# A change to a kernel

A Trainium2 kernel in Tile for eight cores. Each change is traced through the code before it is run; then its result is given, and at the end why.

## The inputs

From the reference program:

~~~python
kernel_name = 'mk_decoder_postln_d1_seqx_r8_bc095a'
~~~

The reference program's inputs, by name, type and shape, before any split over the cores:

~~~text
x: bfloat16 [8, 128, 256]
ctx_512: bfloat16 [8, 128, 64]
L0_attn_in_proj_w: bfloat16 [1024, 256]
L0_attn_conv_w: bfloat16 [512, 4]
L0_attn_x_proj_w: bfloat16 [160, 512]
L0_attn_dt_proj_w: bfloat16 [512, 128]
L0_attn_dt_proj_b: bfloat16 [512]
L0_attn_A_log: bfloat16 [512, 16]
L0_attn_D: bfloat16 [512]
L0_attn_out_proj_w: bfloat16 [256, 512]
L0_xattn_Wq: bfloat16 [2048, 256]
L0_xattn_w_kc_q: bfloat16 [16, 128, 192]
L0_xattn_w_kc_kv: bfloat16 [16, 128, 64]
L0_xattn_W_qr: bfloat16 [16, 192, 64]
L0_xattn_W_kr: bfloat16 [16, 64, 64]
L0_xattn_Wo: bfloat16 [256, 2048]
L0_ffn_w_up: bfloat16 [512, 256]
L0_ffn_w_down: bfloat16 [256, 512]
~~~

## The kernel

This version passes the check below.

~~~python
import ml_dtypes
import numpy as np
import concourse.bass as bass
from concourse import mybir
F32 = mybir.dt.float32
BF = mybir.dt.bfloat16
AF = mybir.ActivationFunctionType
OP = mybir.AluOpType
AX = mybir.AxisListType
bf16 = ml_dtypes.bfloat16
ALL8 = ("core_a", "core_b", "hbm")
EPS = 1e-5
MAGIC = 12582912.0
def input_shard_spec():
    return {
        "x": (None, ALL8, None),
        "L0_xattn_Wq": (ALL8, None),
        "L0_xattn_w_kc_q": (ALL8, None, None),
        "L0_xattn_w_kc_kv": (ALL8, None, None),
        "L0_xattn_W_qr": (ALL8, None, None),
        "L0_xattn_W_kr": (ALL8, None, None),
        "L0_xattn_Wo": (None, ALL8),
    }
def _rope(length, dim):
    inv = 1.0 / 10000.0 ** (np.arange(0, dim, 2, dtype=np.float32) / dim)
    f = np.arange(length, dtype=np.float32)[:, None] * inv[None, :]
    return np.repeat(np.sin(f), 2, axis=-1), np.repeat(np.cos(f), 2, axis=-1)
def _consts():
    ident = np.eye(128, dtype=np.float32)
    h = np.array([[1.0]])
    while h.shape[0] < 512:
        h = np.block([[h, h], [h, -h]])
    had = h.reshape(4, 128, 512).transpose(1, 0, 2)
    selc = np.zeros((16, 16, 128), np.float32)
    for n in range(16):
        selc[n, n] = 1.0
    selm = np.zeros((128, 8, 128), np.float32)
    for g in range(2):
        for l in range(8):
            selm[64 * g + l, l] = 1.0
    s, c = _rope(128, 192)
    lo = np.concatenate([np.arange(96), np.arange(32)])
    mid = np.arange(32, 96)
    own = [lo, lo + 96, np.concatenate([mid, mid + 96])]
    swp = [lo + 96, lo, np.concatenate([mid + 96, mid])]
    sgn = [np.ones(128), -np.ones(128), np.concatenate([np.ones(64), -np.ones(64)])]
    tabq = np.zeros((8, 128, 2, 3, 8, 16), np.float32)
    for r in range(8):
        sb, cb = s[16 * r:16 * r + 16], c[16 * r:16 * r + 16]
        for k in range(3):
            tabq[r, :, 0, k] = cb[:, own[k]].T[:, None, :]
            tabq[r, :, 1, k] = (sgn[k][None, :] * sb[:, swp[k]]).T[:, None, :]
    s, c = _rope(128, 64)
    sk = s.copy()
    sk[:, :32] = -s[:, :32]
    tabk = np.stack([c, sk], axis=1)
    return (ident.astype(bf16), had.astype(bf16), selc.astype(bf16), selm.astype(bf16),
            tabq.reshape(8 * 128, 768).astype(bf16), tabk.astype(bf16))
def kernel(tc, ins, outs):
    nc = tc.nc
    V, S, G, T = nc.vector, nc.scalar, nc.gpsimd, nc.tensor
    out = outs[0]
    x, ctx = ins["x"], ins["ctx_512"]
    c_ident, c_had, c_selc, c_selm, c_tabq, c_tabk = _consts()
    d_ident = nc.inline_tensor(c_ident, name="c_ident")
    d_had = nc.inline_tensor(c_had, name="c_had")
    d_selc = nc.inline_tensor(c_selc, name="c_selc")
    d_selm = nc.inline_tensor(c_selm, name="c_selm")
    d_tabq = nc.inline_tensor(c_tabq, name="c_tabq")
    d_tabk = nc.inline_tensor(c_tabk, name="c_tabk")
    with tc.sbuf_pool(name="w", bufs=1) as W, tc.sbuf_pool(name="s3", bufs=3) as S3, \
            tc.psum_pool(name="pm", bufs=6) as PM, tc.psum_pool(name="py", bufs=1) as PY, \
            tc.psum_pool(name="pb", bufs=1) as PB:
        def sb(name, shape, dt=BF, tag=None):
            return W.tile(shape, dt, name=name, tag=tag or name)
        def bank(dt=F32):
            return PM.tile([128, 512 if dt == F32 else 1024], dt, name="bank", tag="bank")
        def bgbank(dt=F32):
            return PB.tile([128, 512 if dt == F32 else 1024], dt, name="bgbank", tag="bgbank")
        wz = sb("wz", [128, 512])
        V.memset(wz[:], 0.0)
        xt = sb("xt", [128, 256])
        nc.sync.dma_start(xt[:], x[:, :, :].rearrange("l b d -> (l b) d"))
        ident = sb("ident", [128, 128])
        nc.scalar.dma_start(ident[:], d_ident[:, :])
        win = sb("win", [128, 8, 256])
        win_src = ins["L0_attn_in_proj_w"][:, :].rearrange("(c p) d -> p c d", p=128)
        nc.sync.dma_start(win[:, 0:4, :], win_src[:, 0:4, :])
        convw = sb("convw", [128, 4, 4])
        nc.scalar.dma_start(convw[:], ins["L0_attn_conv_w"][:, :].rearrange("(c p) k -> p c k", p=128))
        alog = sb("alog", [128, 4, 16])
        nc.scalar.dma_start(alog[:], ins["L0_attn_A_log"][:, :].rearrange("(c p) n -> p c n", p=128))
        nc.sync.dma_start(win[:, 4:8, :], win_src[:, 4:8, :])
        wx = sb("wx", [128, 512])
        nc.sync.dma_start(wx[:], ins["L0_attn_x_proj_w"][0:128, :])
        wdt = sb("wdt", [128, 4, 128])
        nc.sync.dma_start(wdt[:], ins["L0_attn_dt_proj_w"][:, :].rearrange("(c p) r -> p c r", p=128))
        biasw = sb("biasw", [128, 512])
        V.memset(biasw[:], 0.0)
        wxb = sb("wxb", [32, 512])
        nc.sync.dma_start(wxb[:], ins["L0_attn_x_proj_w"][128:160, :])
        nc.sync.dma_start(biasw[0:1, :], ins["L0_attn_dt_proj_b"][:].unsqueeze(0))
        wqr = sb("wqr", [96, 2, 2, 64])
        for hf in range(2):
            nc.sync.dma_start(wqr[:, hf], ins["L0_xattn_W_qr"][:, 96 * hf:96 * hf + 96, :].rearrange("g q r -> q g r"))
        wkr = sb("wkr", [64, 2, 64])
        nc.sync.dma_start(wkr[:], ins["L0_xattn_W_kr"][:, :, :].rearrange("g d r -> d g r"))
        wo = sb("wo", [128, 2, 256])
        nc.sync.dma_start(wo[:], ins["L0_xattn_Wo"][:, :].rearrange("(t p) k -> p t k", p=128))
        wq = sb("wq", [128, 2, 256])
        nc.sync.dma_start(wq[:], ins["L0_xattn_Wq"][:, :].rearrange("(g k) d -> k g d", g=2))
        wkq = sb("wkq", [128, 2, 192])
        nc.sync.dma_start(wkq[:], ins["L0_xattn_w_kc_q"][:, :, :].rearrange("g k q -> k g q"))
        wkv = sb("wkv", [128, 2, 64])
        nc.sync.dma_start(wkv[:], ins["L0_xattn_w_kc_kv"][:, :, :].rearrange("g k q -> k g q"))
        dvec = sb("dvec", [128, 4])
        nc.sync.dma_start(dvec[:], ins["L0_attn_D"][:].rearrange("(c p) -> p c", p=128))
        selc = sb("selc", [16, 16, 128])
        nc.sync.dma_start(selc[:], d_selc[:, :, :])
        wout = sb("wout", [128, 2, 512])
        nc.sync.dma_start(wout[:], ins["L0_attn_out_proj_w"][:, :].rearrange("(t p) d -> p t d", p=128))
        ctxt = sb("ctxt", [128, 8, 64])
        nc.sync.dma_start(ctxt[:], ctx[:, :, :].rearrange("l k d -> k l d"))
        tabk = sb("tabk", [128, 2, 64])
        nc.sync.dma_start(tabk[:], d_tabk[:, :, :])
        wup = sb("wup", [128, 4, 256])
        nc.sync.dma_start(wup[:], ins["L0_ffn_w_up"][:, :].rearrange("(t p) d -> p t d", p=128))
        wdn = sb("wdn", [128, 2, 512])
        nc.sync.dma_start(wdn[:], ins["L0_ffn_w_down"][:, :].rearrange("(t p) d -> p t d", p=128))
        tabq = sb("tabq", [128, 2, 384])
        pid = nc.sync.partition_id()
        nc.sync.dma_start(tabq[:].rearrange("p a c -> p (a c)"), d_tabq[bass.ds(pid * 128, 128), :])
        selm = sb("selm", [128, 8, 128])
        nc.sync.dma_start(selm[:], d_selm[:, :, :])
        had = sb("had", [128, 4, 512])
        nc.sync.dma_start(had[:], d_had[:, :, :])
        def warm(n, w=512, front=False):
            ps = PY.tile([128, 512], F32, name="psY", tag="psY") if front else bgbank()
            for _ in range(n):
                T.matmul(ps[:, 0:w], wz[:, 0:128], wz[:, 0:w], start=True, stop=True)
        def tpose(src, nblk, n=128, ps=None, o=0):
            ps = ps or bank(BF)
            for t in range(nblk):
                T.transpose(ps[:, o + t * n:o + t * n + n], src[:, t * 128:t * 128 + 128], ident[:])
            return ps
        def flat(t):
            return t.rearrange("p a b -> p (a b)")
        ET = mybir.EngineType
        order = tc.manual_schedule(engines={ET.PE, ET.DVE, ET.Activation, ET.Pool})
        order.__enter__()
        dum = sb("dum", [128, 1], F32)
        xpad = sb("xpad", [128, 4, 176])
        V.memset(xpad[:, :, 0:48], 0.0)
        xpal = sb("xpal", [128, 4, 176])
        V.memset(xpal[:, :, 0:48], 0.0)
        ones = sb("ones", [128, 128])
        V.memset(ones[:], 1.0)
        mhalf = sb("mhalf", [128, 1], F32)
        G.memset(mhalf[:], -0.5)
        onesf = sb("onesf", [128, 128], F32)
        G.memset(onesf[:], 1.0)
        magic = sb("magic", [128, 1], F32)
        G.memset(magic[:], MAGIC)
        qr0 = sb("qr0", [128, 2, 128])
        qr1 = sb("qr1", [128, 3, 64])
        krb = sb("krb", [128, 128])
        nm = [sb("nm%d" % lh, [128, 128]) for lh in range(2)]
        for t in (qr0, qr1, krb, nm[0], nm[1]):
            G.memset(t[:], 0.0)
        kv1 = sb("kv1", [128, 8, 80])
        G.memset(kv1[:, :, 64:80], 1.0)
        warm(7, front=True)
        aexp = sb("aexp", [128, 64], F32)
        xT = sb("xT", [128, 2, 128])
        winT = sb("winT", [128, 2, 2, 512])
        def win_transposed(half, t, e):
            ps = bank(BF)
            for c in range(4):
                T.transpose(ps[:, c * 128:c * 128 + 128], win[:, half * 4 + c, t * 128:t * 128 + 128], ident[:])
            if e is V:
                V.tensor_copy(winT[:, half, t], ps[:, 0:512])
            else:
                S.copy(winT[:, half, t], ps[:, 0:512])
        def in_proj(half):
            ps = bank()
            for c in range(4):
                for t in range(2):
                    T.matmul(ps[:, c * 128:c * 128 + 128], winT[:, half, t, c * 128:c * 128 + 128], xT[:, t, :],
                             start=(t == 0), stop=(t == 1))
            return ps
        cdiag = sb("cdiag", [128, 4, 4, 128])
        def conv_diag(e, c):
            e.tensor_tensor(cdiag[:, c], ident[:].unsqueeze(1).to_broadcast([128, 4, 128]),
                            convw[:, c, :].unsqueeze(2).to_broadcast([128, 4, 128]), OP.mult)
        adiag = sb("adiag", [128, 4, 16, 128])
        def a_diag(e, idx):
            for i in idx:
                e.tensor_scalar(adiag[:, i // 16, i % 16, :], ident[:], aexp[:, i:i + 1], -1.0, OP.mult, OP.mult)
        ps = tpose(xt, 2)
        V.tensor_copy(flat(xT[:]), ps[:, 0:256])
        for t in range(2):
            win_transposed(0, t, V if t == 0 else S)
        warm(2, front=True)
        S.activation(aexp[:], flat(alog[:]), AF.Exp)
        conv_diag(G, 3)
        conv_diag(V, 0)
        conv_diag(V, 1)
        a_diag(G, range(1, 56, 2))
        psx = in_proj(0)
        pxin = psx[:].rearrange("p (c t) -> p c t", c=4)
        S.copy(xpad[:, :, 48:176], pxin)
        conv_diag(V, 2)
        V.tensor_tensor(xpal[:, :, 48:176], pxin, xpad[:, :, 48:176], OP.subtract)
        psxc = bank()
        def conv(i, src):
            for c in range(4):
                for k in range(4):
                    T.matmul(psxc[:, c * 128:c * 128 + 128], cdiag[:, c, k, :], src[:, c, k * 16:k * 16 + 128],
                             start=(k == 0 and i == 0 and c == 0), stop=(k == 3 and i == 1), skip_group_check=True)
        win_transposed(1, 0, S)
        S.activation(dum[:], mhalf[:], AF.Silu)
        conv(0, xpad)
        win_transposed(1, 1, V)
        conv(1, xpal)
        wxT = sb("wxT", [128, 4, 160])
        a_diag(V, range(0, 12, 2))
        ps = bank(BF)
        for c in range(4):
            T.transpose(ps[:, c * 160:c * 160 + 128], wx[:, c * 128:c * 128 + 128], ident[:])
            T.transpose(ps[:, c * 160 + 128:c * 160 + 160], wxb[:, c * 128:c * 128 + 128], ident[0:32, 0:32])
        V.tensor_copy(flat(wxT[:]), ps[:, 0:640])
        psz = in_proj(1)
        wdtT = sb("wdtT", [128, 512])
        ps = tpose(flat(wdt[:]), 4)
        u = sb("u", [128, 4, 128])
        uf = sb("uf", [128, 4, 128], F32)
        ul = sb("ul", [128, 4, 128])
        S.activation(flat(u[:]), psxc[:], AF.Silu)
        S.activation(flat(uf[:]), psxc[:], AF.Silu)
        V.tensor_tensor(ul[:], uf[:], u[:], OP.subtract)
        V.tensor_copy(wdtT[:], ps[:, 0:512])
        send = sb("send", [128, 1536])
        every = sb("every", [128, 8, 1536])
        foldT = sb("foldT", [128, 768])
        wk = wkq[:].rearrange("p g (h q) -> p g h q", h=2)
        def fold_q(t):
            ps = bgbank()
            lq = wq[:, :, t * 128:t * 128 + 128]
            T.matmul(ps[:, 0:256].rearrange("p (h q) -> p h q", h=2)[:, :, 0:96], lq[:, 0], wk[:, 0],
                     start=True, stop=True, skip_group_check=True)
            T.matmul(ps[:, 0:256].rearrange("p (h q) -> p h q", h=2)[:, :, 96:128], lq[:, 1], wk[:, 1, :, 0:32],
                     start=False, stop=True, skip_group_check=True)
            T.matmul(ps[:, 256:384].rearrange("p (h q) -> p h q", h=2), lq[:, 1], wk[:, 1, :, 32:96],
                     start=False, stop=True, skip_group_check=True)
            return ps
        zs = sb("zs", [128, 4, 128])
        S.activation(flat(zs[:]), psz[:], AF.Silu)
        S.activation(dum[:], mhalf[:], AF.Softplus)
        psr = bank()
        psdt = bank()
        psbc = bank()
        for c in range(4):
            T.matmul(psr[:, 0:128], wxT[:, c, 0:128], u[:, c, :], start=(c == 0), stop=False)
        for c in range(4):
            T.matmul(psdt[:, c * 128:c * 128 + 128], biasw[:, c * 128:c * 128 + 128], ones[:], start=(c == 0), stop=False,
                     skip_group_check=True)
        for c in range(4):
            T.matmul(psbc[:, 0:16], u[:, c, :], wxT[:, c, 128:144], start=(c == 0), stop=(c == 3))
        for c in range(4):
            T.matmul(psr[:, 0:128], wxT[:, c, 0:128], ul[:, c, :], start=False, stop=(c == 3))
        for j in (1, 0):
            for i, src in enumerate((u, ul)):
                for c in range(4):
                    T.matmul(psbc[0:16, 128 + 128 * j:256 + 128 * j], wxT[:, c, 128 + 16 * j:144 + 16 * j], src[:, c, :],
                             start=(c == 0 and i == 0), stop=(c == 3 and i == 1))
        dtr = sb("dtr", [128, 128])
        V.tensor_copy(dtr[:], psr[:, 0:128])
        dtl = sb("dtl", [128, 128])
        V.tensor_tensor(dtl[:], psr[:, 0:128], dtr[:], OP.subtract)
        delta = sb("delta", [128, 4, 128])
        for i, src in enumerate((dtr, dtl)):
            for c in range(4):
                T.matmul(psdt[:, c * 128:c * 128 + 128], wdtT[:, c * 128:c * 128 + 128], src[:], start=False, stop=(i == 1),
                         skip_group_check=True)
        a_diag(V, range(12, 16, 2))
        cT = sb("cT", [16, 128])
        V.tensor_copy(cT[:], psbc[0:16, 256:384])
        btok = sb("btok", [128, 16])
        V.tensor_copy(btok[:], psbc[:, 0:16])
        bdiag = sb("bdiag", [128, 8, 16, 16])
        def b_diag(e, l):
            e.tensor_tensor(bdiag[:, l], btok[:].unsqueeze(2).to_broadcast([128, 16, 16]),
                            ident[:, l * 16:l * 16 + 16].unsqueeze(1).to_broadcast([128, 16, 16]), OP.mult)
        b_diag(V, 0)
        S.activation(flat(delta[:]), psdt[:], AF.Softplus)
        S.activation(dum[:], mhalf[:], AF.Exp)
        a_diag(V, range(16, 22, 2))
        du = sb("du", [128, 4, 128])
        V.tensor_tensor(du[:], delta[:], u[:], OP.mult)
        bcr = sb("bcr", [16, 256], F32)
        bcT = sb("bcT", [16, 128], F32)
        psft = PY.tile([128, 1024], BF, name="psYb", tag="psY")
        for hf in range(2):
            T.transpose(psft[:, hf * 96:hf * 96 + 96], wqr[:, hf].rearrange("q g r -> q (g r)"), ident[0:96, 0:96])
        T.transpose(psft[:, 192:256], wkr[:].rearrange("d g r -> d (g r)"), ident[0:64, 0:64])
        for g in range(2):
            for t in range(2):
                T.transpose(psft[:, 256 + g * 256 + t * 128:256 + g * 256 + t * 128 + 128],
                            wo[:, t, g * 128:g * 128 + 128], ident[:])
        cb = sb("cb", [128, 8, 16, 16])
        def c_bcast(q, e, ps):
            for j in range(4):
                T.matmul(ps[:, j * 128:j * 128 + 128], selc[:, q * 4 + j, :], cT[:], start=True, stop=True)
            dst = cb[:, :, q * 4:q * 4 + 4, :].rearrange("p l n b -> p n l b")
            src = ps[:].rearrange("p (n l b) -> p n l b", n=4, l=8)
            if e is S:
                S.copy(dst, src)
            else:
                V.tensor_copy(dst, src)
        LH = ((1, 4), (4, 8))
        dA = [[sb("dA%d%d" % (p, i), [128, b - a, 2, 16, 16]) for i, (a, b) in enumerate(LH)] for p in range(2)]
        def decay(i, k, ps=None):
            l0, l1 = LH[i]
            nt = 16 * (l1 - l0)
            p, c, q = k // 4, (k // 2) % 2, k % 2
            ps = ps or bank()
            for j in range(8):
                T.matmul(ps[:, j * nt:j * nt + nt], adiag[:, 2 * p + c, 8 * q + j, :],
                         delta[:, 2 * p + c, 16 * l0:16 * l1], start=True, stop=True)
            S.activation(dA[p][i][:, :, c, 8 * q:8 * q + 8, :].rearrange("p l n b -> p n l b"),
                         ps[:, 0:8 * nt].rearrange("p (n l b) -> p n l b", n=8, l=l1 - l0), AF.Exp)
        def pybank():
            return PY.tile([128, 512], F32, name="psY", tag="psY")
        YG = ((1, 3), (3, 5), (5, 7), (7, 8))
        pcs = [sb("pc%d" % i, [128, 4, 16, b - a, 16]) for i, (a, b) in enumerate(YG)]
        hps = [[None] * 8, [None] * 8]
        hsb = [[None] * 8, [None] * 8]
        prs = [[None] * 8, [None] * 8]
        duT = sb("duT", [128, 512])
        def dbu(p, l):
            ps = bank()
            for c in range(2):
                T.matmul(ps[:, c * 256:c * 256 + 256], duT[:, (2 * p + c) * 128:(2 * p + c) * 128 + 128],
                         bdiag[:, l].rearrange("p n b -> p (n b)"), start=(c == 0), stop=(l == 0 and c == 1),
                         skip_group_check=True)
            hps[p][l] = ps
        def carry(p, l):
            T.matmul(hps[p][l][:], ident[:], prs[p][l][:], start=False, stop=True, skip_group_check=True)
        def evac(p, l):
            h = S3.tile([128, 512], BF, name="h", tag="h%d" % p)
            S.copy(h[:], hps[p][l][:])
            hsb[p][l] = h
        def product(p, l):
            i = 0 if l < LH[0][1] else 1
            pr = S3.tile([128, 512], BF, name="pr", tag="pr%d" % p)
            src = hsb[p][l - 1] or hps[p][l - 1]
            V.tensor_tensor(pr[:], dA[p][i][:, l - LH[i][0]].rearrange("p c n b -> p (c n b)"), src[:], OP.mult)
            prs[p][l] = pr
        def ymul(p, l):
            yi = [k for k, (a, b) in enumerate(YG) if a <= l < b][0]
            for c in range(2):
                e = V if p == 0 or l >= 6 else G
                e.tensor_tensor(pcs[yi][:, 2 * p + c, :, l - YG[yi][0], :],
                                prs[p][l][:, c * 256:c * 256 + 256].rearrange("p (n b) -> p n b", n=16),
                                cb[:, l], OP.mult)
        def ysum(yi, ns):
            a, b = YG[yi]
            for n in ns:
                T.matmul(psY[:, :, a * 16:b * 16], ident[:], pcs[yi][:, :, n].rearrange("p c l b -> p c (l b)"),
                         start=(yi == 0 and n == 0), stop=(yi == 3 and n == 15), skip_group_check=True)
        ddiag = sb("ddiag", [128, 4, 128])
        dcb = sb("dcb", [128, 4, 128])
        woutT = sb("woutT", [128, 4, 256])
        wsum = sb("wsum", [128, 2], F32)
        wscr = sb("wscr", [128, 1024])
        kvc = sb("kvc", [128, 8, 64])
        kvs = sb("kvs", [128, 8, 64])
        def fold_m():
            ps = bgbank()
            qr1f = flat(qr1[:])
            for k, lhs in enumerate((qr0[:, 0], qr0[:, 1], qr1f[:, 0:128], qr1f[:, 64:192])):
                T.matmul(ps[:, k * 128:k * 128 + 128], lhs, krb[:], start=True, stop=True)
            S.copy(send[:, 768:1280], ps[:])
        def fold_v():
            ps = bgbank()
            for g in range(2):
                T.matmul(ps[64 * g:64 * g + 64, 0:256], wkv[:, g, :], foldT[:, g * 256 + 256:g * 256 + 512], start=True, stop=True)
            S.copy(send[:, 1280:1536], ps[:, 0:256])
        def fold_qs(t):
            ps = fold_q(t)
            S.copy(send[:, t * 384:t * 384 + 384], ps[:, 0:384])
        for k in range(2):
            decay(0, k)
        psd = tpose(flat(du[:]), 4)
        V.tensor_copy(duT[:], psd[:, 0:512])
        a_diag(V, range(22, 32, 2))
        for k in (2, 3):
            decay(0, k)
        S.copy(bcr[:], psbc[0:16, 128:384])
        dbu(0, 0)
        b_diag(G, 1)
        b_diag(G, 2)
        a_diag(V, range(32, 48, 2))
        decay(0, 4)
        decay(0, 5)
        product(0, 1)
        a_diag(V, range(48, 56, 2))
        a_diag(V, range(56, 64))
        decay(0, 6)
        decay(0, 7)
        dbu(1, 0)
        dbu(0, 1)
        carry(0, 1)
        S.copy(foldT[:], psft[:, 0:768])
        pq = foldT[:, 0:192].rearrange("p (h q) -> p h q", h=2)
        G.tensor_copy(qr0[0:64, :, 0:96], pq[0:64])
        G.tensor_copy(qr0[64:128, :, 96:128], pq[64:128, :, 0:32])
        G.tensor_copy(qr1[64:128, 0:2, :], pq[64:128, :, 32:96])
        G.tensor_copy(qr1[64:128, 2, :], pq[64:128, 0, 32:96])
        for g in range(2):
            G.tensor_copy(krb[64 * g:64 * g + 64, 64 * g:64 * g + 64], foldT[64 * g:64 * g + 64, 192:256])
        c_bcast(0, S, bgbank())
        product(1, 1)
        c_bcast(1, V, bgbank())
        dbu(1, 1)
        carry(1, 1)
        c_bcast(2, S, bank())
        c_bcast(3, V, bank())
        product(0, 2)
        for l in range(3, 7):
            b_diag(G, l)
        dbu(0, 2)
        carry(0, 2)
        dbu(1, 2)
        product(1, 2)
        carry(1, 2)
        ymul(0, 1)
        ymul(1, 1)
        decay(1, 0, bgbank())
        decay(1, 1, pybank())
        product(0, 3)
        decay(1, 2)
        dbu(0, 3)
        carry(0, 3)
        product(1, 3)
        decay(1, 3)
        dbu(1, 3)
        carry(1, 3)
        ymul(0, 2)
        ymul(1, 2)
        decay(1, 4, bgbank())
        decay(1, 5, pybank())
        decay(1, 6, bgbank())
        decay(1, 7)
        product(0, 4)
        dbu(0, 4)
        carry(0, 4)
        product(1, 4)
        dbu(1, 4)
        carry(1, 4)
        ymul(0, 3)
        fold_m()
        G.tensor_tensor(bcT[:], bcr[:, 0:128], bcr[:, 128:256], OP.mult)
        fold_v()
        fold_qs(0)
        fold_qs(1)
        ymul(1, 3)
        psY = PY.tile([128, 4, 128], F32, name="psY", tag="psY")
        ysum(0, range(0, 8))
        product(0, 5)
        dbu(0, 5)
        carry(0, 5)
        evac(0, 5)
        product(1, 5)
        dbu(1, 5)
        carry(1, 5)
        ymul(0, 4)
        ysum(0, range(8, 16))
        fold_gather = tc.collective(replica_groups=[list(range(8))], shared_outs=[every[:]], sems=1)
        cc = fold_gather.__enter__()
        (recv,) = cc.sems
        cc.remote_dma_broadcast_einops(every[:], send[:], remote_sem=recv, repeat="R p f -> S p R f")
        ymul(1, 4)
        product(0, 6)
        dbu(0, 6)
        carry(0, 6)
        evac(0, 6)
        product(1, 6)
        dbu(1, 6)
        carry(1, 6)
        ymul(0, 5)
        ymul(1, 5)
        G.tensor_tensor(ddiag[:], ident[:].unsqueeze(1).to_broadcast([128, 4, 128]),
                        dvec[:].unsqueeze(2).to_broadcast([128, 4, 128]), OP.mult)
        pscb = bgbank()
        T.matmul(pscb[:, 0:128], onesf[0:16, :], bcT[:], start=True, stop=True)
        product(0, 7)
        product(1, 7)
        ymul(0, 6)
        ymul(1, 6)
        ymul(0, 7)
        ymul(1, 7)
        V.tensor_tensor(dcb[:], du[:], pscb[:, 0:128].unsqueeze(1).to_broadcast([128, 4, 128]), OP.mult)
        ysum(1, range(16))
        for t in range(2):
            ps = bgbank(BF) if t else bank(BF)
            for c in range(4):
                T.transpose(ps[:, c * 128:c * 128 + 128], wout[:, t, c * 128:c * 128 + 128], ident[:])
            S.copy(woutT[:, :, t * 128:t * 128 + 128], ps[:, 0:512].rearrange("p (c k) -> p c k", c=4))
        S.activation(wscr[:], flat(wup[:]), AF.Abs, accum_out=wsum[:, 0:1])
        S.activation(wscr[:], flat(wdn[:]), AF.Abs, accum_out=wsum[:, 1:2])
        G.tensor_tensor(kvc[:], ctxt[:], tabk[:, 0:1, :].to_broadcast([128, 8, 64]), OP.mult)
        G.tensor_tensor(kvs[:, :, 0:32], ctxt[:, :, 32:64], tabk[:, 1:2, 0:32].to_broadcast([128, 8, 32]), OP.mult)
        G.tensor_tensor(kvs[:, :, 32:64], ctxt[:, :, 0:32], tabk[:, 1:2, 32:64].to_broadcast([128, 8, 32]), OP.mult)
        G.tensor_tensor(kv1[:, :, 0:64], kvc[:], kvs[:], OP.add)
        cc.wait_inc(recv, 16, acquire=[every[:]])
        fold_gather.__exit__(None, None, None)
        for c in range(4):
            T.matmul(psY[:, c, :], ddiag[:, c, :], u[:, c, :], start=False, stop=False, skip_group_check=True)
        T.matmul(flat(psY[:]), ident[:], flat(dcb[:]), start=False, stop=False, skip_group_check=True)
        ysum(2, range(16))
        ysum(3, range(16))
        yg = sb("yg", [128, 4, 128])
        for k in range(2):
            V.tensor_tensor(yg[:, 2 * k:2 * k + 2], psY[:, 2 * k:2 * k + 2], zs[:, 2 * k:2 * k + 2], OP.mult)
        def layernorm(src, dst, name):
            st = sb(name + "st", [128, 6], F32)
            mv = sb(name + "mv", [128, 2], F32)
            V.bn_stats(st[:], src)
            V.bn_aggr(mv[:], st[:])
            ve = sb(name + "ve", [128, 1], F32)
            rstd = sb(name + "rs", [128, 1], F32)
            V.tensor_scalar(ve[:], mv[:, 1:2], EPS, None, OP.add)
            G.tensor_tensor(rstd[:], ve[:], mhalf[:], OP.pow)
            V.tensor_scalar(dst, src, mv[:, 0:1], rstd[:], OP.subtract, OP.mult)
        pso = bank()
        T.matmul(pso[:, 0:256], ident[:], xt[:], start=True, stop=False)
        for c in range(4):
            T.matmul(pso[:, 0:256], yg[:, c, :], woutT[:, c, :], start=False, stop=(c == 3))
        kvT = sb("kvT", [128, 8, 128])
        for lh in range(2):
            ps = bank(BF)
            for j in range(4):
                for g in range(2):
                    T.transpose(ps[64 * g:64 * g + 64, j * 128:j * 128 + 128], kv1[:, lh * 4 + j, 0:64], ident[:])
            S.copy(flat(kvT[:, lh * 4:lh * 4 + 4]), ps[:, 0:512])
        pss = bank()
        T.matmul(pss[:, 0:2], onesf[:], wsum[:], start=True, stop=True)
        warm(3)
        x1 = sb("x1", [128, 256])
        layernorm(pso[:, 0:256], x1[:], "l1")
        ps = tpose(x1, 2)
        x1T = sb("x1T", [128, 2, 128])
        V.tensor_copy(flat(x1T[:]), ps[:, 0:256])
        wsc = sb("wsc", [128, 2], F32)
        V.tensor_scalar(wsc[:], pss[:, 0:2], 1.0 / 131072.0, EPS, OP.mult, OP.max)
        thr = sb("thr", [128, 2], F32)
        nthr = sb("nthr", [128, 2], F32)
        V.tensor_scalar(thr[:], wsc[:], 0.5, None, OP.mult)
        V.tensor_scalar(nthr[:], wsc[:], -0.5, None, OP.mult)
        tern = []
        for i, w in enumerate((wup, wdn)):
            wf = flat(w[:])
            qa = sb("qa%d" % i, [128, 1024])
            qb = sb("qb%d" % i, [128, 1024], tag="qbt")
            G.tensor_scalar(qa[:], wf, thr[:, i:i + 1], None, OP.is_gt)
            G.tensor_scalar(qb[:], wf, nthr[:, i:i + 1], None, OP.is_lt)
            G.tensor_tensor(qa[:], qa[:], qb[:], OP.subtract)
            tern.append(qa)
        qkvT = sb("qkvT", [128, 8, 8, 16])
        qcs = [None] * 8
        psks = [None, None]
        def q_big(r):
            ps = bank()
            for k in range(3):
                for t in range(2):
                    T.matmul(ps[:, k * 128:k * 128 + 128], every[:, r, t * 384 + k * 128:t * 384 + k * 128 + 128],
                             x1T[:, t, :], start=(t == 0), stop=(t == 1))
            qb = S3.tile([128, 384], BF, name="qb")
            S.copy(qb[:], ps[:, 0:384])
            qc = S3.tile([128, 384], BF, name="qc")
            V.tensor_tensor(qc[:], qb[:], tabq[:, 0], OP.mult)
            qs = S3.tile([128, 384], BF, name="qs")
            V.tensor_tensor(qs[:], qb[:], tabq[:, 1], OP.mult)
            qcs[r] = (qc, qs)
        def q_key(r):
            half, hp = r // 4, r % 4
            if hp == 0:
                psks[half] = PY.tile([128, 512], F32, name="psY", tag="psY") if half == 0 else bgbank()
            qc, qs = qcs[r]
            terms = ((qc, 0, 0), (qc, 1, 1), (qc, 2, 2), (qs, 0, 1), (qs, 1, 0), (qs, 2, 3))
            for i, (src, k, m) in enumerate(terms):
                T.matmul(psks[half][:, hp * 128:hp * 128 + 128], every[:, r, 768 + m * 128:768 + m * 128 + 128],
                         src[:, k * 128:k * 128 + 128], start=(i == 0), stop=(i == 5))
            if hp == 3:
                S.copy(qkvT[:, :, half * 4:half * 4 + 4, :].rearrange("p l a b -> p a l b"),
                       psks[half][:].rearrange("p (a l b) -> p a l b", a=4, l=8))
        q_big(0)
        q_big(1)
        for r in range(8):
            if r + 2 < 8:
                q_big(r + 2)
            q_key(r)
        nmT = [sb("nmT%d" % lh, [128, 128]) for lh in range(2)]
        def row_scores(lh):
            pr2 = [bank(), bank()]
            for j in range(4):
                l = lh * 4 + j
                for g in range(2):
                    T.matmul(pr2[g][:, j * 128:j * 128 + 128], qkvT[64 * g:64 * g + 64, l].rearrange("p a b -> p (a b)"),
                             kvT[64 * g:64 * g + 64, l, :], start=True, stop=True)
            return pr2
        def row_max(lh, g, ps):
            V.tensor_reduce(nm[lh][:, 64 * g + lh * 4:64 * g + lh * 4 + 4], ps[:].rearrange("p (l k) -> p l k", l=4),
                            AX.X, OP.max, negate=True)
        def key_scores(lh):
            pr2 = [bank(), bank()]
            for j in range(4):
                l = lh * 4 + j
                for g in range(2):
                    T.matmul(pr2[g][:, j * 128:j * 128 + 128], kvT[64 * g:64 * g + 64, l, :],
                             qkvT[64 * g:64 * g + 64, l].rearrange("p a b -> p (a b)"), start=(j == 0), stop=False,
                             skip_group_check=True)
            return pr2
        def less_max(lh, pr2):
            for j in range(4):
                l = lh * 4 + j
                for g in range(2):
                    T.matmul(pr2[g][:, j * 128:j * 128 + 128], selm[64 * g:64 * g + 64, l, :], nmT[lh][64 * g:64 * g + 64, :],
                             start=False, stop=True, skip_group_check=True)
            for g in range(2):
                S.activation(flat(pT[:, g, lh * 4:lh * 4 + 4, :]), pr2[g][:], AF.Exp)
        pT = sb("pT", [128, 2, 8, 128], tag="pc0")
        rows = [row_scores(0), row_scores(1)]
        keys = [key_scores(0)]
        row_max(0, 0, rows[0][0])
        row_max(0, 1, rows[0][1])
        row_max(1, 0, rows[1][0])
        keys.append(key_scores(1))
        ps = tpose(nm[0], 1, ps=bgbank(BF))
        V.tensor_copy(nmT[0][:], ps[:, 0:128])
        row_max(1, 1, rows[1][1])
        less_max(0, keys[0])
        ps = tpose(nm[1], 1, ps=PY.tile([128, 1024], BF, name="psYb", tag="psY"))
        V.tensor_copy(nmT[1][:], ps[:, 0:128])
        less_max(1, keys[1])
        ctxr = sb("ctxr", [128, 8, 2, 64], tag="pc3")
        rsum = sb("rsum", [128, 4, 4], F32)
        ctxn = sb("ctxn", [128, 8, 8, 16], tag="pc2")
        pvs = []
        def ctx_norm(i):
            V.tensor_tensor(ctxr[:, (i // 2) * 4:(i // 2) * 4 + 4, i % 2, :], pvs[i][:, :, 0:64],
                            rsum[:, i, :].unsqueeze(2).to_broadcast([128, 4, 64]), OP.mult)
        def ctx_t(lh):
            ps = bgbank(BF)
            for j in range(4):
                T.transpose(ps[:, j * 128:j * 128 + 128], ctxr[:, lh * 4 + j].rearrange("p g d -> p (g d)"), ident[:])
            dst = ctxn[:, :, lh * 4:lh * 4 + 4, :].rearrange("p a l b -> p l a b")
            src = ps[:, 0:512].rearrange("p (l a b) -> p l a b", l=4, a=8)
            if lh:
                V.tensor_copy(dst, src)
            else:
                S.copy(dst, src)
        for i in range(4):
            ps = bank()
            pv = ps[:, 0:260].rearrange("p (l k) -> p l k", l=4)
            for j in range(4):
                l = (i // 2) * 4 + j
                T.matmul(pv[:, j, :], pT[:, i % 2, l, :], kv1[:, l, 0:65], start=True, stop=True)
            pvs.append(pv)
            warm(1, front=True)
            V.reciprocal(rsum[:, i, :], pv[:, :, 64])
            if i == 3:
                ctx_t(0)
            ctx_norm(i)
        ctx_t(1)
        pso = bank()
        T.matmul(pso[:, 0:256], ident[:], x1[:], start=True, stop=False)
        for r in range(8):
            T.matmul(pso[:, 0:256], ctxn[:, r].rearrange("p l b -> p (l b)"), every[:, r, 1280:1536], start=False, stop=(r == 7))
        wT = []
        for i in range(2):
            nt, nj = (4, 2) if i == 0 else (2, 4)
            wt = sb("wT%d" % i, [128, nj, nt * 128])
            ps = bank(BF)
            for j in range(nj):
                for t in range(nt):
                    o = j * nt * 128 + t * 128
                    T.transpose(ps[:, o:o + 128], tern[i][:, t * nj * 128 + j * 128:t * nj * 128 + j * 128 + 128], ident[:])
            S.copy(flat(wt[:]), ps[:])
            wT.append(wt)
        wupT, wdnT = wT
        x2 = sb("x2", [128, 256])
        layernorm(pso[:, 0:256], x2[:], "l2")
        ps = tpose(x2, 2)
        x2T = sb("x2T", [128, 2, 128])
        V.tensor_copy(flat(x2T[:]), ps[:, 0:256])
        psf = bank()
        for j in range(2):
            T.matmul(psf[:, 0:256], x2T[:, j, :], had[:, j, 0:256], start=(j == 0), stop=(j == 1))
        warm(5)
        m1 = sb("m1", [128, 4], F32)
        V.tensor_reduce(m1[:, 0:1], psf[:, 0:256], AX.X, OP.max, apply_absolute_value=True)
        V.tensor_scalar(m1[:, 1:2], m1[:, 0:1], 16.0 * EPS, 1.0 / 127.0, OP.max, OP.mult)
        V.reciprocal(m1[:, 2:3], m1[:, 1:2])
        tq = sb("tq", [128, 256], F32)
        V.tensor_scalar(tq[:], psf[:, 0:256], m1[:, 2:3], MAGIC, OP.mult, OP.add)
        q1 = sb("q1", [128, 256])
        V.tensor_scalar(q1[:], tq[:], MAGIC, 127.0, OP.subtract, OP.min)
        cs = sb("cs", [128, 4], F32)
        G.tensor_scalar(cs[:, 0:1], m1[:, 1:2], wsc[:, 0:1], 1.0 / 16.0, OP.mult, OP.mult)
        G.tensor_tensor(cs[:, 1:2], cs[:, 0:1], cs[:, 0:1], OP.mult)
        G.tensor_scalar(cs[:, 2:3], cs[:, 1:2], 1.0 / float(np.sqrt(512.0)), None, OP.mult)
        G.tensor_scalar(cs[:, 3:4], cs[:, 2:3], 127.0, None, OP.mult)
        ps = tpose(q1, 2)
        q1T = sb("q1T", [128, 2, 128])
        V.tensor_scalar(flat(q1T[:]), ps[:, 0:256], -127.0, None, OP.max)
        rl = sb("rl", [128, 512], F32, tag="uf")
        r2 = sb("r2", [128, 4, 128])
        for k in range(2):
            psh = bank()
            for f in range(2):
                for j in range(2):
                    o = (2 * k + f) * 128
                    T.matmul(psh[:, f * 128:f * 128 + 128], wupT[:, j, o:o + 128], q1T[:, j, :], start=(j == 0), stop=(j == 1))
            S.activation(rl[:, 256 * k:256 * k + 256], psh[:, 0:256], AF.Relu)
            V.tensor_tensor(flat(r2[:, 2 * k:2 * k + 2]), rl[:, 256 * k:256 * k + 256], rl[:, 256 * k:256 * k + 256], OP.mult)
        warm(2)
        psy = [bank(), bank()]
        for f in range(4):
            for k in range(2):
                T.matmul(psy[k][:, 0:256], r2[:, f, :], had[:, f, 256 * k:256 * k + 256], start=(f == 0), stop=(f == 3))
        warm(6)
        mx = sb("mx", [128, 2], F32)
        for k in range(2):
            V.tensor_reduce(mx[:, k:k + 1], psy[k][:, 0:256], AX.X, OP.max, apply_absolute_value=True)
        mm = sb("mm", [128, 1], F32)
        V.tensor_tensor(mm[:], mx[:, 0:1], mx[:, 1:2], OP.max)
        me = sb("me", [128, 1], F32)
        V.tensor_scalar(me[:], mm[:], cs[:, 2:3], EPS, OP.mult, OP.max)
        mr = sb("mr", [128, 1], F32)
        V.reciprocal(mr[:], me[:])
        msc = sb("msc", [128, 1], F32)
        V.tensor_tensor(msc[:], mr[:], cs[:, 3:4], OP.mult)
        osc = sb("osc", [128, 1], F32)
        G.tensor_scalar(osc[:], me[:], wsc[:, 1:2], 1.0 / 127.0, OP.mult, OP.mult)
        ty = sb("ty", [128, 512], F32, tag="wscr")
        q2 = sb("q2", [128, 512])
        S.activation(ty[:, 256:512], psy[1][:, 0:256], AF.Identity, bias=magic[:], scale=msc[:])
        V.tensor_scalar(ty[:, 0:256], psy[0][:, 0:256], msc[:], MAGIC, OP.mult, OP.add)
        q2T = sb("q2T", [128, 4, 128])
        for k in range(2):
            V.tensor_scalar(q2[:, 256 * k:256 * k + 256], ty[:, 256 * k:256 * k + 256], MAGIC, 127.0, OP.subtract, OP.min)
        for k in range(2):
            ps = tpose(q2[:, 256 * k:256 * k + 256], 2)
            V.tensor_scalar(flat(q2T[:, 2 * k:2 * k + 2]), ps[:, 0:256], -127.0, None, OP.max)
        psd = bank()
        for f in range(4):
            T.matmul(psd[:, 0:256], q2T[:, f, :], wdnT[:, f, :], start=(f == 0), stop=(f == 3))
        x3 = sb("x3", [128, 256], F32)
        V.scalar_tensor_tensor(x3[:], psd[:, 0:256], osc[:], x2[:], OP.mult, OP.add)
        mine = sb("mine", [128, 256])
        layernorm(x3[:], mine[:], "l3")
        order.__exit__(None, None, None)
        gat = sb("gat", [64, 16, 256])
        with tc.collective(replica_groups=[list(range(8))], shared_outs=[gat[:]], sems=1) as cc:
            (recv,) = cc.sems
            cc.remote_dma_broadcast_einops(gat[:], mine[:], remote_sem=recv, repeat="R (l b) d -> S (l R) b d", sizes={"l": 8})
            cc.wait_inc(recv, 16, acquire=[gat[:]])
        flat_out = out[:, :, :].rearrange("l (r b) d -> (l r) b d", r=8)
        nc.sync.dma_start(flat_out[0:32], gat[0:32])
        nc.scalar.dma_start(flat_out[32:64], gat[32:64])
~~~

## The check

Each version is built for the chip and then run in the instruction-level simulator with its race detector on. The run must end, and the outputs must be finite and agree with the reference within bounds. A version can fail by a data race, a semaphore race, a deadlock, NaN or inf, wrong values, a read of memory that it has not written, or a refusal by the build. The simulator fills memory that was never written with NaN and refuses most reads of bytes that still belong to an earlier tile. Tile gives a tile its slot at its first write; tiles of one tag take their slots in the order in which the code first writes them, while other ready work may be reordered; a deadlock over slots is found when the kernel is built.

## Change 1, to the kernel above

~~~diff
--- before.py
+++ after.py
@@ -97,8 +97,9 @@
         nc.sync.dma_start(wdt[:], ins["L0_attn_dt_proj_w"][:, :].rearrange("(c p) r -> p c r", p=128))
         biasw = sb("biasw", [128, 512])
         V.memset(biasw[:], 0.0)
-        wxb = sb("wxb", [32, 512])
-        nc.sync.dma_start(wxb[:], ins["L0_attn_x_proj_w"][128:160, :])
+        wxb = sb("wxb", [128, 512])
+        V.memset(wxb[:], 0.0)
+        nc.sync.dma_start(wxb[0:32, :], ins["L0_attn_x_proj_w"][128:160, :])
         nc.sync.dma_start(biasw[0:1, :], ins["L0_attn_dt_proj_b"][:].unsqueeze(0))
         wqr = sb("wqr", [96, 2, 2, 64])
         for hf in range(2):
@@ -164,6 +165,8 @@
         qr0 = sb("qr0", [128, 2, 128])
         qr1 = sb("qr1", [128, 3, 64])
         krb = sb("krb", [128, 128])
+        nident = sb("nident", [128, 128])
+        G.tensor_scalar(nident[:], ident[:], -1.0, None, OP.mult)
         nm = [sb("nm%d" % lh, [128, 128]) for lh in range(2)]
         for t in (qr0, qr1, krb, nm[0], nm[1]):
             G.memset(t[:], 0.0)
@@ -181,11 +184,11 @@
                 V.tensor_copy(winT[:, half, t], ps[:, 0:512])
             else:
                 S.copy(winT[:, half, t], ps[:, 0:512])
-        def in_proj(half):
+        def in_proj(half, cs=range(4)):
             ps = bank()
-            for c in range(4):
+            for c in cs:
                 for t in range(2):
-                    T.matmul(ps[:, c * 128:c * 128 + 128], winT[:, half, t, c * 128:c * 128 + 128], xT[:, t, :],
+                    T.matmul(ps[:, (c - cs[0]) * 128:(c - cs[0]) * 128 + 128], winT[:, half, t, c * 128:c * 128 + 128], xT[:, t, :],
                              start=(t == 0), stop=(t == 1))
             return ps
         cdiag = sb("cdiag", [128, 4, 4, 128])
@@ -196,6 +199,9 @@
         def a_diag(e, idx):
             for i in idx:
                 e.tensor_scalar(adiag[:, i // 16, i % 16, :], ident[:], aexp[:, i:i + 1], -1.0, OP.mult, OP.mult)
+        def a_diag_act(idx):
+            for i in idx:
+                S.activation(adiag[:, i // 16, i % 16, :], nident[:], AF.Copy, scale=aexp[:, i:i + 1])
         ps = tpose(xt, 2)
         V.tensor_copy(flat(xT[:]), ps[:, 0:256])
         for t in range(2):
@@ -206,45 +212,58 @@
         conv_diag(V, 0)
         conv_diag(V, 1)
         a_diag(G, range(1, 56, 2))
-        psx = in_proj(0)
-        pxin = psx[:].rearrange("p (c t) -> p c t", c=4)
-        S.copy(xpad[:, :, 48:176], pxin)
+        psxs = [in_proj(0, (0, 1)), in_proj(0, (2, 3))]
+        psxc = [bank(), bank()]
+        def split_x(h):
+            pxin = psxs[h][:, 0:256].rearrange("p (c t) -> p c t", c=2)
+            S.copy(xpad[:, 2 * h:2 * h + 2, 48:176], pxin)
+            V.tensor_tensor(xpal[:, 2 * h:2 * h + 2, 48:176], pxin, xpad[:, 2 * h:2 * h + 2, 48:176], OP.subtract)
+        def conv(h, i, src):
+            for c in range(2):
+                for k in range(4):
+                    T.matmul(psxc[h][:, c * 128:c * 128 + 128], cdiag[:, 2 * h + c, k, :],
+                             src[:, 2 * h + c, k * 16:k * 16 + 128],
+                             start=(k == 0 and i == 0 and c == 0), stop=(k == 3 and i == 1), skip_group_check=True)
+        split_x(0)
         conv_diag(V, 2)
-        V.tensor_tensor(xpal[:, :, 48:176], pxin, xpad[:, :, 48:176], OP.subtract)
-        psxc = bank()
-        def conv(i, src):
-            for c in range(4):
-                for k in range(4):
-                    T.matmul(psxc[:, c * 128:c * 128 + 128], cdiag[:, c, k, :], src[:, c, k * 16:k * 16 + 128],
-                             start=(k == 0 and i == 0 and c == 0), stop=(k == 3 and i == 1), skip_group_check=True)
-        win_transposed(1, 0, S)
+        split_x(1)
         S.activation(dum[:], mhalf[:], AF.Silu)
-        conv(0, xpad)
-        win_transposed(1, 1, V)
-        conv(1, xpal)
+        conv(0, 0, xpad)
+        conv(0, 1, xpal)
+        win_transposed(1, 0, V)
+        a_diag(V, range(0, 6, 2))
+        conv(1, 0, xpad)
+        conv(1, 1, xpal)
         wxT = sb("wxT", [128, 4, 160])
-        a_diag(V, range(0, 12, 2))
-        ps = bank(BF)
-        for c in range(4):
-            T.transpose(ps[:, c * 160:c * 160 + 128], wx[:, c * 128:c * 128 + 128], ident[:])
-            T.transpose(ps[:, c * 160 + 128:c * 160 + 160], wxb[:, c * 128:c * 128 + 128], ident[0:32, 0:32])
-        V.tensor_copy(flat(wxT[:]), ps[:, 0:640])
-        psz = in_proj(1)
-        wdtT = sb("wdtT", [128, 512])
-        ps = tpose(flat(wdt[:]), 4)
         u = sb("u", [128, 4, 128])
         uf = sb("uf", [128, 4, 128], F32)
         ul = sb("ul", [128, 4, 128])
-        S.activation(flat(u[:]), psxc[:], AF.Silu)
-        S.activation(flat(uf[:]), psxc[:], AF.Silu)
-        V.tensor_tensor(ul[:], uf[:], u[:], OP.subtract)
+        def silu_u(h):
+            S.activation(flat(u[:, 2 * h:2 * h + 2]), psxc[h][:, 0:256], AF.Silu)
+            S.activation(flat(uf[:, 2 * h:2 * h + 2]), psxc[h][:, 0:256], AF.Silu)
+        def low_u(h):
+            V.tensor_tensor(ul[:, 2 * h:2 * h + 2], uf[:, 2 * h:2 * h + 2], u[:, 2 * h:2 * h + 2], OP.subtract)
+        silu_u(0)
+        a_diag_act(range(40, 44, 2))
+        win_transposed(1, 1, V)
+        ps = bank(BF)
+        for c in range(4):
+            T.transpose(ps[:, c * 256:c * 256 + 128], wx[:, c * 128:c * 128 + 128], ident[:])
+            T.transpose(ps[:, c * 256 + 128:c * 256 + 256], wxb[:, c * 128:c * 128 + 128], ident[:])
+        low_u(0)
+        V.tensor_copy(wxT[:], ps[:].rearrange("p (c k) -> p c k", c=4)[:, :, 0:160])
+        silu_u(1)
+        a_diag_act(range(44, 46, 2))
+        psz = in_proj(1)
+        low_u(1)
+        wdtT = sb("wdtT", [128, 512])
+        ps = tpose(flat(wdt[:]), 4)
         V.tensor_copy(wdtT[:], ps[:, 0:512])
         send = sb("send", [128, 1536])
         every = sb("every", [128, 8, 1536])
         foldT = sb("foldT", [128, 768])
         wk = wkq[:].rearrange("p g (h q) -> p g h q", h=2)
-        def fold_q(t):
-            ps = bgbank()
+        def fold_q(t, ps):
             lq = wq[:, :, t * 128:t * 128 + 128]
             T.matmul(ps[:, 0:256].rearrange("p (h q) -> p h q", h=2)[:, :, 0:96], lq[:, 0], wk[:, 0],
                      start=True, stop=True, skip_group_check=True)
@@ -256,6 +275,10 @@
         zs = sb("zs", [128, 4, 128])
         S.activation(flat(zs[:]), psz[:], AF.Silu)
         S.activation(dum[:], mhalf[:], AF.Softplus)
+        a_diag(V, range(6, 12, 2))
+        a_diag_act(range(46, 50, 2))
+        bcr = sb("bcr", [16, 256], F32)
+        bcT = sb("bcT", [16, 128], F32)
         psr = bank()
         psdt = bank()
         psbc = bank()
@@ -268,11 +291,6 @@
             T.matmul(psbc[:, 0:16], u[:, c, :], wxT[:, c, 128:144], start=(c == 0), stop=(c == 3))
         for c in range(4):
             T.matmul(psr[:, 0:128], wxT[:, c, 0:128], ul[:, c, :], start=False, stop=(c == 3))
-        for j in (1, 0):
-            for i, src in enumerate((u, ul)):
-                for c in range(4):
-                    T.matmul(psbc[0:16, 128 + 128 * j:256 + 128 * j], wxT[:, c, 128 + 16 * j:144 + 16 * j], src[:, c, :],
-                             start=(c == 0 and i == 0), stop=(c == 3 and i == 1))
         dtr = sb("dtr", [128, 128])
         V.tensor_copy(dtr[:], psr[:, 0:128])
         dtl = sb("dtl", [128, 128])
@@ -282,7 +300,13 @@
             for c in range(4):
                 T.matmul(psdt[:, c * 128:c * 128 + 128], wdtT[:, c * 128:c * 128 + 128], src[:], start=False, stop=(i == 1),
                          skip_group_check=True)
-        a_diag(V, range(12, 16, 2))
+        for j in (1, 0):
+            for i, src in enumerate((u, ul)):
+                for c in range(4):
+                    T.matmul(psbc[0:16, 128 + 128 * j:256 + 128 * j], wxT[:, c, 128 + 16 * j:144 + 16 * j], src[:, c, :],
+                             start=(c == 0 and i == 0), stop=(c == 3 and i == 1))
+        a_diag(V, range(12, 22, 2))
+        S.copy(bcr[:], psbc[0:16, 128:384])
         cT = sb("cT", [16, 128])
         V.tensor_copy(cT[:], psbc[0:16, 256:384])
         btok = sb("btok", [128, 16])
@@ -291,15 +315,12 @@
         def b_diag(e, l):
             e.tensor_tensor(bdiag[:, l], btok[:].unsqueeze(2).to_broadcast([128, 16, 16]),
                             ident[:, l * 16:l * 16 + 16].unsqueeze(1).to_broadcast([128, 16, 16]), OP.mult)
-        b_diag(V, 0)
         S.activation(flat(delta[:]), psdt[:], AF.Softplus)
         S.activation(dum[:], mhalf[:], AF.Exp)
-        a_diag(V, range(16, 22, 2))
         du = sb("du", [128, 4, 128])
         V.tensor_tensor(du[:], delta[:], u[:], OP.mult)
-        bcr = sb("bcr", [16, 256], F32)
-        bcT = sb("bcT", [16, 128], F32)
-        psft = PY.tile([128, 1024], BF, name="psYb", tag="psY")
+        b_diag(V, 0)
+        psft = bgbank(BF)
         for hf in range(2):
             T.transpose(psft[:, hf * 96:hf * 96 + 96], wqr[:, hf].rearrange("q g r -> q (g r)"), ident[0:96, 0:96])
         T.transpose(psft[:, 192:256], wkr[:].rearrange("d g r -> d (g r)"), ident[0:64, 0:64])
@@ -375,20 +396,19 @@
         wscr = sb("wscr", [128, 1024])
         kvc = sb("kvc", [128, 8, 64])
         kvs = sb("kvs", [128, 8, 64])
-        def fold_m():
-            ps = bgbank()
+        def fold_m(ps):
             qr1f = flat(qr1[:])
             for k, lhs in enumerate((qr0[:, 0], qr0[:, 1], qr1f[:, 0:128], qr1f[:, 64:192])):
                 T.matmul(ps[:, k * 128:k * 128 + 128], lhs, krb[:], start=True, stop=True)
             S.copy(send[:, 768:1280], ps[:])
-        def fold_v():
-            ps = bgbank()
+        def fold_v(ps):
             for g in range(2):
                 T.matmul(ps[64 * g:64 * g + 64, 0:256], wkv[:, g, :], foldT[:, g * 256 + 256:g * 256 + 512], start=True, stop=True)
             S.copy(send[:, 1280:1536], ps[:, 0:256])
-        def fold_qs(t):
-            ps = fold_q(t)
+        def fold_qs(t, ps):
+            ps = fold_q(t, ps)
             S.copy(send[:, t * 384:t * 384 + 384], ps[:, 0:384])
+        a_diag_act(range(50, 60, 2))
         for k in range(2):
             decay(0, k)
         psd = tpose(flat(du[:]), 4)
@@ -396,21 +416,41 @@
         a_diag(V, range(22, 32, 2))
         for k in (2, 3):
             decay(0, k)
-        S.copy(bcr[:], psbc[0:16, 128:384])
         dbu(0, 0)
         b_diag(G, 1)
         b_diag(G, 2)
-        a_diag(V, range(32, 48, 2))
+        a_diag(V, range(32, 40, 2))
+        a_diag(V, (60, 62, 57, 59, 61, 63))
         decay(0, 4)
         decay(0, 5)
+        decay(0, 6)
         product(0, 1)
-        a_diag(V, range(48, 56, 2))
-        a_diag(V, range(56, 64))
-        decay(0, 6)
         decay(0, 7)
         dbu(1, 0)
         dbu(0, 1)
         carry(0, 1)
+        c_bcast(0, S, pybank())
+        product(1, 1)
+        c_bcast(1, V, bank())
+        dbu(1, 1)
+        carry(1, 1)
+        c_bcast(2, S, bank())
+        product(0, 2)
+        c_bcast(3, V, bank())
+        decay(1, 0, pybank())
+        for l in range(3, 7):
+            b_diag(G, l)
+        dbu(0, 2)
+        carry(0, 2)
+        product(1, 2)
+        dbu(1, 2)
+        decay(1, 1)
+        carry(1, 2)
+        ymul(0, 1)
+        ymul(1, 1)
+        decay(1, 2)
+        dbu(0, 3)
+        decay(1, 3, pybank())
         S.copy(foldT[:], psft[:, 0:768])
         pq = foldT[:, 0:192].rearrange("p (h q) -> p h q", h=2)
         G.tensor_copy(qr0[0:64, :, 0:96], pq[0:64])
@@ -419,52 +459,30 @@
         G.tensor_copy(qr1[64:128, 2, :], pq[64:128, 0, 32:96])
         for g in range(2):
             G.tensor_copy(krb[64 * g:64 * g + 64, 64 * g:64 * g + 64], foldT[64 * g:64 * g + 64, 192:256])
-        c_bcast(0, S, bgbank())
-        product(1, 1)
-        c_bcast(1, V, bgbank())
-        dbu(1, 1)
-        carry(1, 1)
-        c_bcast(2, S, bank())
-        c_bcast(3, V, bank())
-        product(0, 2)
-        for l in range(3, 7):
-            b_diag(G, l)
-        dbu(0, 2)
-        carry(0, 2)
-        dbu(1, 2)
-        product(1, 2)
-        carry(1, 2)
-        ymul(0, 1)
-        ymul(1, 1)
-        decay(1, 0, bgbank())
-        decay(1, 1, pybank())
         product(0, 3)
-        decay(1, 2)
-        dbu(0, 3)
         carry(0, 3)
         product(1, 3)
-        decay(1, 3)
         dbu(1, 3)
+        decay(1, 4, bgbank())
         carry(1, 3)
         ymul(0, 2)
         ymul(1, 2)
-        decay(1, 4, bgbank())
         decay(1, 5, pybank())
-        decay(1, 6, bgbank())
-        decay(1, 7)
+        decay(1, 6)
+        decay(1, 7, bgbank())
+        dbu(0, 4)
         product(0, 4)
-        dbu(0, 4)
         carry(0, 4)
+        ymul(0, 3)
+        ymul(1, 3)
+        dbu(1, 4)
         product(1, 4)
-        dbu(1, 4)
         carry(1, 4)
-        ymul(0, 3)
-        fold_m()
+        fold_m(bgbank())
         G.tensor_tensor(bcT[:], bcr[:, 0:128], bcr[:, 128:256], OP.mult)
-        fold_v()
-        fold_qs(0)
-        fold_qs(1)
-        ymul(1, 3)
+        fold_v(bank())
+        fold_qs(0, bank())
+        fold_qs(1, bgbank())
         psY = PY.tile([128, 4, 128], F32, name="psY", tag="psY")
         ysum(0, range(0, 8))
         product(0, 5)
@@ -476,11 +494,11 @@
         carry(1, 5)
         ymul(0, 4)
         ysum(0, range(8, 16))
+        ymul(1, 4)
         fold_gather = tc.collective(replica_groups=[list(range(8))], shared_outs=[every[:]], sems=1)
         cc = fold_gather.__enter__()
         (recv,) = cc.sems
         cc.remote_dma_broadcast_einops(every[:], send[:], remote_sem=recv, repeat="R p f -> S p R f")
-        ymul(1, 4)
         product(0, 6)
         dbu(0, 6)
         carry(0, 6)
~~~

### Trace

**Step 1. Hunks in order.**
- `wxb` grows from [32,512] to [128,512], is cleared on DVE, and its DMA fills rows 0:32.
- New SBUF tile `nident`, written on Pool from `ident`.
- `in_proj` takes `cs`; output columns are shifted by `cs[0]`.
- New `a_diag_act` on ScalarE, with `AF.Copy` and a [128,1] scale.
- Input projection, convolution and SiLU are split into halves: `psxs`, `psxc` of two banks each. wx transposes use a 256-column pitch.
- `bcr`, `bcT` defined earlier; the psbc row products, `bcr` copy and `b_diag(V, 0)` move.
- `psft` moves from tag psY to bgbank.
- The fold helpers take `ps`. Decay, broadcast, `dbu`, `product` and `ymul` calls are reordered with other bank tags.
- `ymul(1, 4)` moves ahead of the gather.

**Step 2. wxb.** Are all 128 rows written before the full-height transpose? `V.memset(wxb[:], 0.0)` covers them, then the DMA overwrites 0:32; both touch one tile, so Tile orders them and the transposes. Trip c=0 writes columns 0:128 and 128:256; c=3 writes 768:896 and 896:1024. In bf16 that is 2048 bytes, one bank. The copy takes `[:, :, 0:160]`, giving 128 columns of wx and 32 of wxb, the shape of `wxT`. These bf16 transposes do not accumulate, so the bank holds exactly those values.

**Step 3. nident and a_diag_act.** `nident` is written on Pool, SBUF to SBUF, before `a_diag_act` first reads it. `aexp` is fp32 [128,1] slices from the earlier Exp. The product is -aexp on the diagonal and zero elsewhere, as in the DVE form. The Trainium skill's ScalarE page gives scale as an immediate or a per-partition pointer and lists copy as a filler of every set. Whether the builder takes a pointer scale with Copy is not printed; nothing shown refuses it.

**Step 4. Is every adiag block still written before its decay?** Pool: odd 1..55. DVE: 0,2,4; 6,8,10; 12..20; 22..30; 32..38; then 60,62,57,59,61,63. ScalarE: 40,42; 44; 46,48; 50,52,54,56,58. The union is 0..63, each once. `decay(0, 0)` reads 0..7, all issued above it. `decay(0, 3)` reads 24..31, after `range(22, 32, 2)`. `decay(0, 5)` reads 40..47: even ones from ScalarE, odd ones from Pool. `decay(0, 7)` reads 56..63, where 56 and 58 are ScalarE's and the rest come from the DVE tuple, above it.

**Step 5. Split projection and convolution.** `in_proj(0, (2, 3))` writes c=2 at 0:128 and c=3 at 128:256, and `split_x(1)` reads 0:256 into slices 2:4. `conv(0, 0, xpad)` starts at c=0,k=0, which clears the bank's bits; c=1 then overwrites on clear bits; `conv(0, 1, xpal)` accumulates. The second half uses its own bank, so its start clears nothing of the first. `conv_diag(V, 2)` and `conv_diag(G, 3)` precede `conv(1, ...)`. The largest source column is 48+128=176, within the tile.

**Step 6. Early bank slots and engine order.** Can the six slots of tag bank wedge? First writes in order: xt, win(0,0), win(0,1), psxs0, psxs1, psxc0, then win(1,0), psxc1, win(1,1), wx, psz, wdt, psr, psdt, psbc. The seventh needs one release; xt was copied long before. wx follows split_x, which frees psxs0. wdt can take psxc0, freed by `silu_u(0)`, whose inputs come from earlier PE work. DVE's `low_u(0)` sits before the wxT copy and waits only on ScalarE's `silu_u(0)`, which waits on conv(0,*), already issued. psdt and psbc take slots freed by `silu_u(1)` and earlier copies. Executing in code order never has more than six live, so no cycle arises here.

**Step 7. psbc.** The [:,0:16] group closes before the row groups begin. j=1 writes 256:384, then j=0 starts and clears bits in quadrant 0, not data; the finished groups are never added to again. `S.copy(bcr[:], ...)` and the `cT`, `btok` copies follow in code, and Tile serializes same-bank access by different engines.

**Step 8. psft in the single bgbank slot.** Does another bgbank tile come before its last read? Between the transposes and `S.copy(foldT[:], psft[:, 0:768])` come `c_bcast(0, S, pybank())`, `decay(1, 0, pybank())`, `decay(1, 3, pybank())` and plain banks only. The next bgbank is `decay(1, 4, bgbank())`, below the copy. The `foldT` readers (qr0, qr1, krb, fold_v) are all later. Tag psY sees c_bcast(0), decay(1,0), decay(1,3), decay(1,5), each consumed by ScalarE at once, then the long-lived `psY` opens; its next user is `q_key` after yg. Both single-slot tags therefore alternate cleanly.

**Step 9. Scan slots.** `hps[p][l-1]` lives until `product(p,l)`, or only until `evac(p,l-1)` where that is called. At `dbu(0, 3)`, hps(0,2) and hps(1,2) are live, and decay(1,1), decay(1,2) have been evacuated: at most five with the new tile. At `dbu(0, 4)`: hps(0,3) and hps(1,3). At `fold_qs(0, bank())`: hps(0,4) and hps(1,4). No first write meets six live tiles. Each `carry(p,l)` stays after its `dbu(p,l)` and `product(p,l)`, including dbu(0,4) now ahead of product(0,4).

**Step 10. Data of the scan.** `product(0, 4)` needs dA[0][1], from decay(1,0..3), all above; `product(1, 4)` needs decay(1,4..7), also above. bdiag 0 is written after `du` and before `dbu(0, 0)`; 1 and 2 before dbu(0,1); 3..6 before dbu(0,3). All four `c_bcast` calls precede `ymul(0, 1)`. Tag pr has three slots: at product(0,4), pr1 and pr2 were already consumed by ymul(0,1) and ymul(0,2), so one remains live.

**Step 11. Folds, gather, space.** Four folds write all of `send`: 768:1280, 1280:1536, 0:384, 384:768, before the broadcast. Moving `ymul(1, 4)` ahead of the collective only needs product(1,4), long issued; no semaphore is altered. SBUF grows by 256 bytes for `nident`; wxb keeps 1024 bytes per partition. A rough sum is near 204,500 against about 212,800, outside the narrow margin.

**Step 12. Forecast.** No fault was found. The riskiest new access is `psft` held in the one bgbank slot across the scan; the line that closes it is `S.copy(foldT[:], psft[:, 0:768])`, standing above `decay(1, 4, bgbank())`. The remaining doubt is the builder's handling of Copy with a pointer scale. The version is expected to pass.

Verdict before the run: it passes the check (chance of passing: 87 in 100).

### Result

The version passed the check.

## Why change 1 passed

A near version read memory that it had not written, or went out of bounds:

~~~text
concourse.bass_interp.WorkerFailure: Worker process crashed during simulation: 1 (exit code 1), 2 (exit code 1), 3 (exit code 1), 4 (exit code 1), 5 (exit code 1), 6 (exit code 1), 7 (exit code 1), 8 (exit code 1)
Worker 1 raised RuntimeError: Attempt to read data for sbuf tensor adiag_208 (id: 50) accessed memory that's uninitialized
(The other workers' errors are in this exception's `raised`, and on stderr.)
~~~

From that version to this one:

~~~diff
--- before.py
+++ after.py
@@ -414,4 +414,5 @@
         psd = tpose(flat(du[:]), 4)
         V.tensor_copy(duT[:], psd[:, 0:512])
+        a_diag(V, range(22, 32, 2))
         for k in (2, 3):
             decay(0, k)
@@ -419,10 +420,10 @@
         b_diag(G, 1)
         b_diag(G, 2)
-        a_diag(V, range(22, 40, 2))
+        a_diag(V, range(32, 40, 2))
         a_diag(V, (60, 62, 57, 59, 61, 63))
         decay(0, 4)
         decay(0, 5)
+        decay(0, 6)
         product(0, 1)
-        decay(0, 6)
         decay(0, 7)
         dbu(1, 0)
~~~

It could most easily have broken in `adiag`, whose diagonals come from three engines in many small calls. With p = k // 4, c = (k // 2) % 2, q = k % 2, `decay(0, 2)` reads blocks 16 to 23 and `decay(0, 3)` blocks 24 to 31. Odd blocks come from Pool's `range(1, 56, 2)`, and 16, 18, 20 from `a_diag(V, range(12, 22, 2))`. Blocks 22, 24, 26, 28 and 30 are written only by `a_diag(V, range(22, 32, 2))`, which stands above `for k in (2, 3):`.

In the near version that line is absent and `a_diag(V, range(22, 40, 2))` follows both decays and `dbu(0, 0)`. The matmuls of `decay(0, 2)` therefore read block 22 before any write in code order; Tile can order a read only behind a write that precedes it. The message names `adiag_208` as uninitialized but no slice; block 22 is likely the first. The deciding rule is the check's: memory must be written before it is read; the order comes from the code.

The other moves keep that rule: `decay(0, 6)` reads 48 to 55, written by ScalarE's even blocks and Pool's odd ones, all issued above it. The simulator pass leaves the chip not run.

The trace in hindsight. The forecast was right. Step 4 decided it: the union of writers covers 0..63 once each, and "after `range(22, 32, 2)`" names the line whose absence failed the near version. It tested `decay(0, 3)` but skipped `decay(0, 2)`, the first reader of block 22; the same line covers it. Step 3's open doubt, `AF.Copy` with a pointer scale, is settled for the builder and simulator; the chip is not run. The space sum in step 11, near 204,500 bytes, recounts to about 202,200.

To carry over. When the filling of one shared tile is split over engines and interleaved with its readers, list for each reader, the first included, the exact blocks it reads, and check that every block's write stands earlier in the code.
